# Six continuous-filter graph convolution layers, then three GIN layers with layer norms

A Trainium2 kernel in raw Bass, and a series of changes to it. Each change is traced through the code, then its result is given.

The kernel runs six edge-filter layers over 162 groups of 512 edges, in K passes of nine iterations of 18 groups, followed by three GIN layers between two layer norms. The sync queue loads indices, attributes and weights. The GPSIMD queue gathers `node_table` rows. The tensor engine does the products and the one-hot scatter into `ps_a`, the scalar engine does the activations and writes the table, and the vector engine does the elementwise work and adds 32-column windows into `aggT`. After each edge phase a node phase over five 512-column chunks updates `hT`, and `project` turns it into the next table. All engines are ordered by explicit semaphores: six per-slot ones for the edge pipeline, and single counters such as `h_done`, `proj_done` and `node_w_free` for the node phases.

## The inputs

The reference program's inputs, by name, type and shape:

~~~text
x: float32 [2500, 128]
src: int32 [82500]
dst: int32 [82500]
edge_attr_100: float32 [82500, 100]
edge_weight: float32 [82500]
L0_gnn_mlp_w1: float32 [6, 100, 128]
L0_gnn_mlp_b1: float32 [6, 128]
L0_gnn_mlp_w2: float32 [6, 128, 128]
L0_gnn_mlp_b2: float32 [6, 128]
L0_gnn_conv_w1: float32 [6, 128, 128]
L0_gnn_conv_w2: float32 [6, 128, 128]
L0_gnn_conv_b2: float32 [6, 128]
L0_gnn_lin_w: float32 [6, 128, 128]
L0_gnn_lin_b: float32 [6, 128]
L1_gnn_W1: float32 [3, 128, 128]
L1_gnn_b1: float32 [3, 128]
L1_gnn_W2: float32 [3, 128, 128]
L1_gnn_b2: float32 [3, 128]
L1_gnn_eps: float32 [3]
~~~

## The kernel

This version passes the check below.

~~~python
import concourse.bass as bass
from concourse import mybir
from contextlib import ExitStack
import math
P = 128
N = 2500
E = 82500
F = 128
G = 100
L0 = 6
L1 = 3
TPG = 4
GE = TPG * P
S = 6
U = 18
Q = U // S
NG = -(-E // GE)
NIT = NG // U
assert NG % U == 0 and U % S == 0
EP = NG * GE
WIN = 32
KMAX = N // WIN + 1
CH = 512
NCH = -(-N // CH)
NP = NCH * CH
START_MAX = N
NCOL = N + WIN
NB = NP // P
BG = NG // (L0 * NIT)
BT = BG * TPG
assert BG * L0 * NIT == NG and BG == Q
COUNT_MAX = 255
CUTOFF = 10.0
LN2 = math.log(2.0)
XCLAMP = 40.0
LN_EPS = 1e-5
EW_W1, EW_W2, EW_B1, EW_N = 0, F, 2 * F, 2 * F + 1
NW_CW2, NW_LIN, NW_NEXT, NW_CB2, NW_LB, NW_N = 0, F, 2 * F, 3 * F, 3 * F + 1, 3 * F + 2
GW_W1, GW_W2, GW_B1, GW_B2, GW_EPS, GW_N = 0, F, 2 * F, 2 * F + 1, 2 * F + 2, 2 * F + 3
COUNT_STEP = {1 + q + 2 * (q // TPG): q for q in range(BT)}
def gnn_program(nc, xT_d, src_d, srcc_d, dst_d, ew_d, attr_d, edge_w_d, b2_d, first_w_d, node_w_d, gin_w_d, ident_d, iota_d, out_d):
    f32, i32, bf16, i16 = mybir.dt.float32, mybir.dt.int32, mybir.dt.bfloat16, mybir.dt.int16
    ACT, ALU, AX = mybir.ActivationFunctionType, mybir.AluOpType, mybir.AxisListType
    RMAX = bass.bass_isa.ReduceOp.max
    table_d = nc.dram_tensor("node_table", [NP, F], f32, kind="Internal").ap()
    with ExitStack() as ctx:
        def sb(name, shape, dt=f32):
            return ctx.enter_context(nc.sbuf_tensor(name, shape, dt))
        def psum(name, n):
            return [ctx.enter_context(nc.psum_tensor(f"{name}{i}", [P, 512], f32)) for i in range(n)]
        def sem(name):
            return ctx.enter_context(nc.semaphore(name))
        def slot_sems(name, n=S):
            return [sem(f"{name}{i}") for i in range(n)]
        hT = sb("hT", [P, NP])
        aggT = sb("aggT", [P, NP])
        ident = sb("ident", [P, P])
        mean_mat = sb("mean_mat", [P, P])
        ones3 = sb("ones3", [3, P], bf16)
        iota = sb("iota", [P, NP], i16)
        half = sb("half", [P, 1])
        half_pi = sb("half_pi", [P, 1])
        eps_col = sb("eps_col", [P, 1])
        edge_w = sb("edge_w", [P, EW_N])
        b1_ln2 = sb("b1_ln2", [P, 1])
        b2_row = sb("b2_row", [1, F])
        b2_rest = sb("b2_rest", [1, 2, F])
        b2_flat = sb("b2_flat", [1, 3, F], bf16)
        b2_parts = sb("b2_parts", [3, GE], bf16)
        node_w = sb("node_w", [P, NW_N])
        cb2_ln2 = sb("cb2_ln2", [P, 1])
        gin_w = sb("gin_w", [P, GW_N])
        eps1 = sb("eps1", [P, 1])
        rel = sb("rel", [P, NG * TPG])
        cut = sb("cut", [P, NG * TPG])
        base_f = sb("base_f", [P, NG])
        base_i = sb("base_i", [P, NG], i32)
        span_max = sb("span_max", [P, 1])
        span_i = sb("span_i", [P, 1], i32)
        span_s = sb("span_s", [P, 1], i32)
        passes = sb("passes", [P, 1], i32)
        counts = sb("counts", [P, NB + 1, NCOL], bf16)
        src_f = sb("src_f", [P, NG * TPG])
        scratch = counts[:, :, :].rearrange("p b n -> p (b n)").bitcast(f32)
        dst_i, src_i, len_raw, len_mask = (scratch[:, i * NG * TPG:(i + 1) * NG * TPG] for i in range(4))
        dst_i, src_i = dst_i.bitcast(i32), src_i.bitcast(i32)
        ends, ends_all, span = (scratch[:, (4 * TPG + 2 * i) * NG:(4 * TPG + min(2 * i + 2, 5)) * NG] for i in range(3))
        ends, ends_all = (t.rearrange("p (a g) -> p a g", a=2) for t in (ends, ends_all))
        src_hot = sb("src_hot", [P, 2, NP], bf16)
        dst_hot = sb("dst_hot", [P, 2, WIN], bf16)
        ones_mat = sb("ones_mat", [P, P], bf16)
        rel_count = sb("rel_count", [P, BT])
        src_count = sb("src_count", [P, BT])
        most_edges = sb("most_edges", [P, 1])
        most_edges_i = sb("most_edges_i", [P, 1], i32)
        attr_buf = sb("attr_buf", [P, S, GE])
        attr = attr_buf[0:G]
        xT = attr_buf[:, 0:NCH, :].rearrange("p c n -> p (c n)")
        idx = sb("idx", [P, S, TPG], i32)
        rows = sb("rows", [P, S, GE])
        stage = rows[:, 0:NCH, :]
        rel_now = sb("rel_now", [P, U * TPG])
        cut_now = sb("cut_now", [P, U * TPG])
        win_now = sb("win_now", [P, WIN])
        xc = sb("xc", [P, 2, GE])
        first_w = xc[:, 1, 0:F]
        ex = sb("ex", [P, 2, GE])
        lg = sb("lg", [P, 2, GE])
        hid = sb("hid", [P, 3, GE])
        msg = sb("msg", [P, 3, GE])
        onehot = sb("onehot", [P, 3, TPG, WIN])
        msg_flat = msg[:, :, :].rearrange("p b n -> p (b n)").bitcast(bf16)
        hi, mid, lo = parts = [src_hot[:, 0, :], src_hot[:, 1, :], msg_flat[:, 0:NP]]
        ps_h, ps_w, ps_a = (psum(name, 2) for name in ("ps_h", "ps_w", "ps_a"))
        ps_pair = ctx.enter_context(nc.psum_tensor("ps_pair", [P, 1024], f32))
        ps_t = [ps_pair[:, 0:512], ps_pair[:, 512:1024]]
        ps_c = ps_pair[:, 0:(NB + 1) * WIN]
        dst_in, first_in, consts_in, consts_set = sem("dst_in"), sem("first_in"), sem("consts_in"), sem("consts_set")
        pre = sem("pre")
        ends_reduced, cosine_done, ready = sem("ends_reduced"), sem("cosine_done"), sem("ready")
        edge_w_in, node_w_in, gin_w_in = sem("edge_w_in"), sem("node_w_in"), sem("gin_w_in")
        b2_split, b2_in = sem("b2_split"), sem("b2_in")
        node_w_free, gin_w_free = sem("node_w_free"), sem("gin_w_free")
        b1_set, cb2_set, eps1_set = sem("b1_set"), sem("cb2_set"), sem("eps1_set")
        table_in = slot_sems("table_in", NCH)
        attr_in, idx_in, rows_in = slot_sems("attr_in"), slot_sems("idx_in"), slot_sems("rows_in")
        mm1_done, clamp_done, log_done, ssp_done = (slot_sems(s) for s in ("mm1_", "clamp_", "log_", "ssp_"))
        mm2_done, msg_done, hot_done, agg_done, add_done = (slot_sems(s) for s in
                                                            ("mm2_", "msg_", "hot_", "agg_", "add_"))
        exp_done = slot_sems("exp_")
        slices_set, win_set, count_slices = sem("slices_set"), sem("win_set"), sem("count_slices")
        tile_hot, tile_counted = slot_sems("tile_hot", TPG), slot_sems("tile_counted", TPG)
        count_added = sem("count_added")
        counts_ready = sem("counts_ready")
        hi_done, mid_done, lo_done, agg_sum, agg_in = (sem(s) for s in
            ("hi_done", "mid_done", "lo_done", "agg_sum", "agg_in"))
        proj_done, proj_copied = sem("proj_done"), sem("proj_copied")
        n_prod1, n_clamp, n_exp, n_act, n_ssp, n_prod2 = (sem(s) for s in
            ("n_prod1", "n_clamp", "n_exp", "n_act", "n_ssp", "n_prod2"))
        x_in = sem("x_in")
        h_done, agg_clear, z_done = sem("h_done"), sem("agg_clear"), sem("z_done")
        ln_sum, ln_mean, ln_dev, ln_sq, ln_var, ln_std, ln_inv, ln_done, ln_keep = (sem(s) for s in
            ("ln_sum", "ln_mean", "ln_dev", "ln_sq", "ln_var", "ln_std", "ln_inv", "ln_done", "ln_keep"))
        out_done = sem("out_done")
        gate = sem("gate")
        table_rows = table_d.rearrange("(c j p) f -> c p j f", j=CH // P, p=P)
        def load_passes(eng):
            eng.wait_ge(ready, 1)
            return eng.value_load(passes[0:1, 0:1], min_val=1, max_val=KMAX)
        class Uses:
            def __init__(self, eng, n):
                self.eng, self.n, self.regs = eng, n, {}
            def value(self, u, scale=1, prime=1):
                key = (u // S + prime, scale)
                if key not in self.regs:
                    self.regs[key] = self.eng.snap((self.n * Q + (key[0] + 1)) * scale)
                return self.regs[key]
            def wait(self, sems, u):
                self.eng.wait_ge(sems[u % S], self.value(u))
            def wait_count(self, sem, j):
                self.eng.wait_ge(sem, self.value(j * S))
            def wait_dma(self, sems, u, dmas=1):
                self.eng.wait_ge(sems[u % S], self.value(u, 16 * dmas, 0))
        def reached(c):
            return min(CH, NCOL - c * CH)
        def col(t, c):
            return t[:, c * CH:(c + 1) * CH]
        def load_most_edges(eng):
            eng.wait_ge(counts_ready, 1)
            return eng.value_load(most_edges_i[0:1, 0:1], min_val=0, max_val=COUNT_MAX + 1)
        block = ctx.enter_context(nc.Block())
        @block.sync
        def _(sp):
            sp.dma_start(dst_i, dst_d).then_inc(dst_in, 16)
            sp.dma_start(first_w, first_w_d).then_inc(first_in, 16)
            sp.dma_start(hT[:, :], xT_d).then_inc(first_in, 16)
            for t, s in ((len_raw, ew_d), (src_i, srcc_d), (ident, ident_d), (iota, iota_d)):
                sp.dma_start(t[:, :], s).then_inc(consts_in, 16)
            K = load_passes(sp)
            def edge_loads(layer, with_attr):
                with sp.Fori(0, K) as k:
                    with sp.Fori(0, NIT) as it:
                        uses = Uses(sp, layer * (K * NIT) + k * NIT + it)
                        for u in range(U):
                            g = it * U + u
                            uses.wait(msg_done, u - S)
                            sp.dma_start(idx[:, u % S, :], src_d[bass.ds(g, 1)].rearrange("a p t -> (a p) t")
                                         ).then_inc(idx_in[u % S], 16)
                            if with_attr:
                                uses.wait(mm1_done, u - S)
                                sp.dma_start(attr[:, u % S, :], attr_d[bass.ds(g, 1)].rearrange("a p t -> (a p) t")
                                             ).then_inc(attr_in[u % S], 16)
            with sp.Fori(0, L0) as layer:
                sp.wait_ge(add_done[(U - 1) % S], layer * (K * (NIT * Q)) + 1)
                sp.dma_start(edge_w[:, :], edge_w_d[bass.ds(layer, 1)].rearrange("a p t -> (a p) t")
                             ).then_inc(edge_w_in, 16)
                sp.dma_start(b2_row[:, :], b2_d[bass.ds(layer, 1)].rearrange("a p t -> (a p) t")
                             ).then_inc(edge_w_in, 16)
                sp.wait_ge(b2_split, layer * 5 + 5)
                for t in range(TPG):
                    sp.dma_start(b2_parts[:, t * F:(t + 1) * F], b2_flat[0:1, :, :]).then_inc(b2_in, 16)
                sp.wait_ge(node_w_free, layer + 1)
                sp.wait_ge(proj_done, layer * NCH + NCH)
                sp.dma_start(node_w[:, :], node_w_d[bass.ds(layer, 1)].rearrange("a p t -> (a p) t")
                             ).then_inc(node_w_in, 16)
                edge_loads(layer, True)
            sp.wait_ge(add_done[(U - 1) % S], L0 * (K * (NIT * Q)) + 1)
            sp.dma_start(xT, xT_d).then_inc(x_in, 16)
            most = load_most_edges(sp)
            with sp.Fori(0, L1) as g:
                sp.wait_ge(gin_w_free, g + 1)
                sp.dma_start(gin_w[:, :], gin_w_d[bass.ds(g, 1)].rearrange("a p t -> (a p) t")
                             ).then_inc(gin_w_in, 16)
                with sp.If(most > COUNT_MAX):
                    edge_loads(L0 + g, False)
        @block.gpsimd
        def _(pool):
            pool.memset(half_pi[:, :], math.pi / 2).then_inc(consts_set, 1)
            pool.memset(half[:, :], 0.5).then_inc(consts_set, 1)
            pool.memset(ones3[:, :], 1.0).then_inc(consts_set, 1)
            pool.memset(ones_mat[:, :], 1.0).then_inc(consts_set, 1)
            pool.memset(mean_mat[:, :], 1.0 / F).then_inc(consts_set, 1)
            pool.memset(eps_col[:, :], LN_EPS).then_inc(consts_set, 1)
            pool.wait_ge(pre, 3)
            pool.partition_all_reduce(ends_all[:, :, :].rearrange("p a g -> p (a g)"),
                                      ends[:, :, :].rearrange("p a g -> p (a g)"), P, RMAX).then_inc(ends_reduced, 1)
            K = load_passes(pool)
            def gather(layer, tables):
                for c in range(NCH):
                    pool.wait_ge(table_in[c], tables * 16)
                    pool.sem_inc(gate, 1)
                with pool.Fori(0, K) as k:
                    with pool.Fori(0, NIT) as it:
                        uses = Uses(pool, layer * (K * NIT) + k * NIT + it)
                        for u in range(U):
                            uses.wait_dma(idx_in, u)
                            uses.wait(msg_done, u - S)
                            pool.sem_inc(gate, 1)
                            for t in range(TPG):
                                pool.indirect_dma_start(
                                    out=rows[:, u % S, t * F:(t + 1) * F], out_offset=None, in_=table_d[:, :],
                                    in_offset=bass.IndirectOffsetOnAxis(ap=idx[:, u % S, t:t + 1], axis=0),
                                ).then_inc(rows_in[u % S], 16)
            with pool.Fori(0, L0) as layer:
                gather(layer, layer + 1)
            most = load_most_edges(pool)
            with pool.If(most > COUNT_MAX):
                with pool.Fori(L0, L0 + L1) as layer:
                    gather(layer, layer + 2)
        @block.tensor
        def _(pe):
            for s in mm1_done + mm2_done + agg_done + tile_counted:
                pe.sem_inc(s, 1)
            def project(c, m, copied):
                pe.wait_ge(proj_copied, copied)
                for j in range(CH // P):
                    mm = pe.matmul(ps_t[c % 2][:, j * P:(j + 1) * P], hT[:, c * CH + j * P:c * CH + (j + 1) * P],
                                   m, start=True, stop=True)
                mm.then_inc(proj_done, 1)
            pe.wait_ge(first_in, 32)
            for c in range(NCH):
                project(c, first_w, c + 1)
            pe.wait_ge(consts_in, 16 * 4)
            pe.wait_ge(consts_set, 6)
            K = load_passes(pe)
            def aggregate(uses, u, source):
                uses.wait(hot_done, u)
                uses.wait(add_done, u - 2)
                for t in range(TPG):
                    mm = pe.matmul(ps_a[u % 2][:, 0:WIN], source[:, t * F:(t + 1) * F], onehot[:, u % 3, t, :],
                                   start=(t == 0), stop=(t == TPG - 1))
                mm.then_inc(agg_done[u % S], 1)
            def count_tile(uses, q):
                j, t = q // TPG, q % TPG
                uses.wait_count(tile_hot[t], j)
                if t == 0:
                    uses.wait_count(count_added, j - 1)
                for b in range(NB + 1):
                    src_side = src_hot[:, q % 2, b * P:(b + 1) * P] if b < NB else ones_mat[:, :]
                    mm = pe.matmul(ps_c[:, b * WIN:(b + 1) * WIN], src_side, dst_hot[:, q % 2, :],
                                   start=(t == 0 and b % (512 // WIN) == 0), stop=(t == TPG - 1),
                                   skip_group_check=True)
                mm.then_inc(tile_counted[t], 1)
            with pe.Fori(0, L0) as layer:
                with pe.Fori(0, K) as k:
                    with pe.Fori(0, NIT) as it:
                        uses = Uses(pe, layer * (K * NIT) + k * NIT + it)
                        for i in range(U + 4):
                            if i == 0:
                                pe.wait_ge(edge_w_in, layer * 32 + 32)
                                pe.wait_ge(b2_in, layer * (16 * TPG) + 16 * TPG)
                            if i < U:
                                uses.wait_dma(attr_in, i)
                                uses.wait(ssp_done, i - 2)
                                pe.matmul(ps_h[i % 2][:, :], edge_w[0:G, EW_W1:EW_W1 + F], attr[:, i % S, :],
                                          start=True, stop=True).then_inc(mm1_done[i % S], 1)
                            u = i - 2
                            if 0 <= u < U:
                                uses.wait(ssp_done, u)
                                uses.wait(msg_done, u - 2)
                                pe.matmul(ps_w[u % 2][:, :], ones3[:, :], b2_parts[:, :], start=True, stop=False)
                                for t in range(TPG):
                                    mm = pe.matmul(ps_w[u % 2][:, t * F:(t + 1) * F], hid[:, u % 3, t * P:(t + 1) * P],
                                                   edge_w[:, EW_W2:EW_W2 + F], start=False, stop=(t == TPG - 1))
                                mm.then_inc(mm2_done[u % S], 1)
                            u = i - 4
                            if u >= 0:
                                uses.wait(msg_done, u)
                                aggregate(uses, u, msg[:, u % 3, :])
                            if i - 1 in COUNT_STEP:
                                count_tile(uses, COUNT_STEP[i - 1])
                pe.wait_ge(node_w_in, layer * 16 + 16)
                pe.wait_ge(add_done[(U - 1) % S], (layer + 1) * (K * (NIT * Q)) + 1)
                for c in range(NCH + 2):
                    if c < NCH:
                        if c >= 2:
                            pe.wait_ge(n_ssp, layer * NCH + c - 1)
                        pe.matmul(ps_h[c % 2][:, :], node_w[:, NW_CW2:NW_CW2 + F], col(aggT, c),
                                  start=True, stop=True).then_inc(n_prod1, 1)
                    d = c - 1
                    if 0 <= d < NCH:
                        pe.wait_ge(n_ssp, layer * NCH + d + 1)
                        if d >= 2:
                            pe.wait_ge(h_done, layer * NCH + d - 1)
                        pe.matmul(ps_w[d % 2][:, :], node_w[:, NW_LIN:NW_LIN + F], hid[:, d % 2, :],
                                  start=True, stop=True).then_inc(n_prod2, 1)
                    d = c - 2
                    if d >= 0:
                        pe.wait_ge(h_done, layer * NCH + d + 1)
                        project(d, node_w[:, NW_NEXT:NW_NEXT + F], layer * NCH + NCH + d + 1)
            def layer_norm(r):
                for c in range(NCH + 1):
                    if c < NCH:
                        pe.wait_ge(ln_sum, r * NCH + c + 1)
                        if c >= 2:
                            pe.wait_ge(ln_dev, r * NCH + c - 1)
                        pe.matmul(ps_h[c % 2][:, :], mean_mat[:, :], col(hT, c), start=True, stop=True
                                  ).then_inc(ln_mean, 1)
                    if c >= 1:
                        d = c - 1
                        pe.wait_ge(ln_sq, r * NCH + d + 1)
                        if d >= 2:
                            pe.wait_ge(ln_std, r * NCH + d - 1)
                        pe.matmul(ps_w[d % 2][:, :], mean_mat[:, :], lg[:, d % 2, :], start=True, stop=True
                                  ).then_inc(ln_var, 1)
            layer_norm(0)
            pe.wait_ge(ln_done, NCH)
            most = load_most_edges(pe)
            with pe.Fori(0, L1) as g:
                pe.wait_ge(gin_w_in, g * 16 + 16)
                for c in range(NCH):
                    pe.wait_ge(h_done, g * NCH + L0 * NCH)
                    project(c, ident[:, :], g * NCH + (L0 + 1) * NCH + c + 1)
                with pe.If(most > COUNT_MAX):
                    with pe.Fori(0, K) as k:
                        with pe.Fori(0, NIT) as it:
                            uses = Uses(pe, (g + L0) * (K * NIT) + k * NIT + it)
                            for u in range(U):
                                uses.wait_dma(rows_in, u, TPG)
                                aggregate(uses, u, rows[:, u % S, :])
                with pe.Else():
                    for c in range(NCH):
                        for r, done in enumerate((hi_done, mid_done, lo_done)):
                            for b in range(NB):
                                if c == 0 and b % (CH // P) == 0:
                                    pe.wait_ge(done, g * NCH + b // (CH // P) + 1)
                                if r == 0 and b == 0:
                                    if c < 2:
                                        pe.wait_ge(proj_copied, g * NCH + (L0 + 2) * NCH + 2)
                                    else:
                                        pe.wait_ge(agg_in, g * NCH + c - 1)
                                mm = pe.matmul(ps_t[c % 2][:, 0:reached(c)], parts[r][:, b * P:(b + 1) * P],
                                               counts[:, b, c * CH:c * CH + reached(c)],
                                               start=(r == 0 and b == 0), stop=(r == 2 and b == NB - 1))
                        mm.then_inc(agg_sum, 1)
                for c in range(NCH + 1):
                    if c < NCH:
                        pe.wait_ge(z_done, g * NCH + c + 1)
                        if c >= 2:
                            pe.wait_ge(n_act, (g + L0) * NCH + c - 1)
                        pe.matmul(ps_h[c % 2][:, :], gin_w[:, GW_W1:GW_W1 + F], xc[:, c % 2, :],
                                  start=True, stop=True).then_inc(n_prod1, 1)
                    if c >= 1:
                        d = c - 1
                        pe.wait_ge(n_act, (g + L0) * NCH + d + 1)
                        if d >= 2:
                            pe.wait_ge(h_done, (g + L0) * NCH + d - 1)
                        pe.matmul(ps_w[d % 2][:, :], gin_w[:, GW_W2:GW_W2 + F], hid[:, d % 2, :],
                                  start=True, stop=True).then_inc(n_prod2, 1)
            layer_norm(1)
            for c in range(NCH):
                pe.wait_ge(ln_done, NCH + c + 1)
                project(c, ident[:, :], (L0 + L1 + 1) * NCH + c + 1)
        @block.scalar
        def _(act):
            act.preload_act_table_set("natural_log_exp_and_others")
            act.sem_inc(proj_copied, 2)
            for s in exp_done + log_done:
                act.sem_inc(s, 1)
            def project(table, c):
                act.wait_ge(proj_done, table * NCH + c + 1)
                act.copy(stage[:, c, :], ps_t[c % 2]).then_inc(proj_copied, 1)
                act.wait_ge(proj_copied, table * NCH + c + 3)
                act.dma_start(table_rows[c], stage[:, c, :].rearrange("p (j f) -> p j f", f=F)
                              ).then_inc(table_in[c], 16)
            for c in range(NCH):
                project(0, c)
            act.wait_ge(consts_set, 6)
            act.wait_ge(pre, 4)
            act.activation(cut[:, :], cut[:, :], ACT.Sin, bias=half_pi[:, :], scale=-math.pi / CUTOFF
                           ).then_inc(cosine_done, 1)
            act.preload_act_table_set("natural_log_exp_and_others")
            K = load_passes(act)
            with act.Fori(0, L0) as layer:
                with act.Fori(0, K) as k:
                    with act.Fori(0, NIT) as it:
                        uses = Uses(act, layer * (K * NIT) + k * NIT + it)
                        for u in range(U):
                            uses.wait(clamp_done, u)
                            act.activation(ex[:, u % 2, :], xc[:, u % 2, :], ACT.Exp).then_inc(exp_done[u % S], 1)
                            uses.wait(exp_done, u)
                            act.activation(lg[:, u % 2, :], ex[:, u % 2, :], ACT.Ln, bias=half[:, :], scale=0.5
                                           ).then_inc(log_done[u % S], 1)
                for c in range(NCH + 2):
                    if c < NCH:
                        act.wait_ge(n_clamp, layer * NCH + c + 1)
                        act.activation(ex[:, c % 2, :], xc[:, c % 2, :], ACT.Exp).then_inc(n_exp, 1)
                        act.wait_ge(n_exp, layer * NCH + c + 1)
                        act.activation(lg[:, c % 2, :], ex[:, c % 2, :], ACT.Ln, bias=half[:, :], scale=0.5
                                       ).then_inc(n_act, 1)
                    if c >= 2:
                        project(layer + 1, c - 2)
            for c in range(NCH):
                act.wait_ge(table_in[c], 16 * (L0 + 1))
            def layer_norm(r):
                for c in range(NCH + 1):
                    if c < NCH:
                        act.wait_ge(ln_dev, r * NCH + c + 1)
                        if c >= 2:
                            act.wait_ge(ln_var, r * NCH + c - 1)
                        act.activation(lg[:, c % 2, :], col(hT, c), ACT.Square).then_inc(ln_sq, 1)
                    if c >= 1:
                        d = c - 1
                        act.wait_ge(ln_var, r * NCH + d + 1)
                        if d >= 2:
                            act.wait_ge(ln_done, r * NCH + d - 1)
                        act.activation(ex[:, d % 2, :], ps_w[d % 2][:, :], ACT.Sqrt, bias=eps_col[:, :]
                                       ).then_inc(ln_std, 1)
            layer_norm(0)
            most = load_most_edges(act)
            with act.Fori(0, L1) as g:
                with act.If(most > COUNT_MAX):
                    for c in range(NCH):
                        project(g + (L0 + 1), c)
                    act.sem_inc(agg_in, NCH)
                with act.Else():
                    for c in range(NCH + 1):
                        if c < NCH:
                            act.wait_ge(proj_done, (g + (L0 + 1)) * NCH + c + 1)
                            act.copy(col(hi, c), ps_t[c % 2]).then_inc(hi_done, 1)
                        if c >= 1:
                            act.wait_ge(proj_copied, (g + (L0 + 1)) * NCH + c + 2)
                            act.copy(col(mid, c - 1), stage[:, c - 1, :]).then_inc(mid_done, 1)
                    act.wait_ge(agg_clear, g + (L0 + 1))
                    for c in range(NCH):
                        act.wait_ge(agg_sum, g * NCH + c + 1)
                        act.copy(aggT[:, c * CH:c * CH + reached(c)], ps_t[c % 2][:, 0:reached(c)]
                                 ).then_inc(agg_in, 1)
                act.wait_ge(gin_w_in, g * 16 + 16)
                for c in range(NCH):
                    act.wait_ge(n_prod1, (g + L0) * NCH + c + 1)
                    if c >= 2:
                        act.wait_ge(n_prod2, (g + L0) * NCH + c - 1)
                    act.activation(hid[:, c % 2, :], ps_h[c % 2][:, :], ACT.Relu,
                                   bias=gin_w[:, GW_B1:GW_B1 + 1]).then_inc(n_act, 1)
            layer_norm(1)
            for c in range(NCH):
                done = (L0 + L1 + 1) * NCH + c
                act.wait_ge(proj_done, done + 1)
                act.copy(stage[:, c, :], ps_t[c % 2]).then_inc(proj_copied, 1)
                act.wait_ge(proj_copied, done + 3)
                full = min((N - c * CH) // P, CH // P)
                act.dma_start(out_d[c * CH:c * CH + full * P, :].rearrange("(j p) f -> p j f", p=P),
                              stage[:, c, 0:full * F].rearrange("p (j f) -> p j f", f=F)).then_inc(out_done, 16)
                rest = min(N - c * CH, CH) - full * P
                if rest:
                    act.dma_start(out_d[c * CH + full * P:N, :], stage[0:rest, c, full * F:(full + 1) * F]
                                  ).then_inc(out_done, 16)
            act.wait_ge(out_done, 16 * (NCH + (1 if N % P else 0)))
        @block.vector
        def _(dve):
            for s in clamp_done + ssp_done + msg_done + hot_done + add_done + tile_hot + [count_added]:
                dve.sem_inc(s, 1)
            dve.sem_inc(node_w_free, 1)
            dve.sem_inc(gin_w_free, 1)
            dve.wait_ge(dst_in, 16)
            dst_f = rel
            dve.tensor_copy(dst_f[:, :], dst_i).then_inc(pre, 1)
            dve.wait_ge(pre, 1)
            grouped = dst_f[:, :].rearrange("p (g t) -> p g t", t=TPG)
            dve.tensor_reduce(base_f[:, :], grouped, AX.X, ALU.min)
            dve.tensor_reduce(ends[:, 1, :], grouped, AX.X, ALU.max).then_inc(pre, 1)
            dve.wait_ge(pre, 2)
            dve.tensor_scalar(ends[:, 0, :], base_f[:, :], -1.0, None, ALU.mult).then_inc(pre, 1)
            dve.wait_ge(consts_in, 16 * 4)
            dve.tensor_scalar(cut[:, :], len_raw, 0.0, CUTOFF, ALU.max, ALU.min).then_inc(pre, 1)
            dve.tensor_scalar(len_mask, len_raw, 0.0, None, ALU.is_ge).then_inc(pre, 1)
            dve.tensor_copy(src_f[:, :], src_i).then_inc(pre, 1)
            dve.wait_ge(ends_reduced, 1)
            dve.tensor_scalar(base_f[:, :], ends_all[:, 0, :], -1.0, None, ALU.mult).then_inc(pre, 1)
            dve.tensor_tensor(span, ends_all[:, 0, :], ends_all[:, 1, :], ALU.add).then_inc(pre, 1)
            dve.wait_ge(pre, 8)
            dve.tensor_reduce(span_max[:, :], span, AX.X, ALU.max).then_inc(pre, 1)
            dve.wait_ge(pre, 9)
            dve.tensor_copy(span_i[:, :], span_max[:, :]).then_inc(pre, 1)
            dve.wait_ge(pre, 10)
            dve.tensor_scalar(span_s[:, :], span_i[:, :], WIN.bit_length() - 1, None, ALU.arith_shift_right
                              ).then_inc(pre, 1)
            dve.wait_ge(pre, 11)
            dve.tensor_scalar(passes[:, :], span_s[:, :], 1.0, None, ALU.add).then_inc(pre, 1)
            dve.wait_ge(pre, 12)
            dve.sem_inc(ready, 1)
            dve.tensor_tensor(grouped, grouped, base_f[:, :].unsqueeze(2).broadcast_to([P, NG, TPG]),
                              ALU.subtract).then_inc(pre, 1)
            dve.scalar_tensor_tensor(out=len_raw, in0=len_raw, scalar=CUTOFF, in1=len_mask,
                                     op0=ALU.is_le, op1=ALU.mult).then_inc(pre, 1)
            dve.wait_ge(cosine_done, 1)
            dve.tensor_scalar(cut[:, :], cut[:, :], 1.0, 0.5, ALU.add, ALU.mult).then_inc(pre, 1)
            dve.wait_ge(pre, 15)
            dve.tensor_tensor(cut[:, :], cut[:, :], len_raw, ALU.mult).then_inc(pre, 1)
            dve.memset(aggT[:, :], 0.0).then_inc(agg_clear, 1)
            dve.wait_ge(pre, 16)
            dve.memset(scratch, 0.0).then_inc(pre, 1)
            dve.wait_ge(pre, 17)
            K = load_passes(dve)
            def one_hot(u, factor):
                for t in range(TPG):
                    j = u * TPG + t
                    if factor:
                        op = dve.tensor_scalar(onehot[:, u % 3, t, :], win_now[:, :], rel_now[:, j:j + 1],
                                               cut_now[:, j:j + 1], ALU.is_equal, ALU.mult)
                    else:
                        op = dve.tensor_scalar(onehot[:, u % 3, t, :], win_now[:, :], rel_now[:, j:j + 1],
                                               None, ALU.is_equal)
                op.then_inc(hot_done[u % S], 1)
            def add_window(uses, u, it):
                start = dve.value_load(base_i[0:1, bass.ds(it * U + u, 1)], min_val=0, max_val=START_MAX)
                window = aggT[:, bass.ds(start, WIN)]
                uses.wait(agg_done, u)
                uses.wait(add_done, u - 1)
                dve.tensor_tensor(window, window, ps_a[u % 2][:, 0:WIN], ALU.add).then_inc(add_done[u % S], 1)
            def window_starts(k, turn):
                dve.tensor_copy(win_now[:, :], iota[:, bass.ds(k * WIN, WIN)]).then_inc(win_set, 1)
                dve.wait_ge(win_set, turn * 2 + 1)
                dve.tensor_scalar(base_i[:, :], base_f[:, :], win_now[:, 0:1], float(START_MAX), ALU.add, ALU.min
                                  ).then_inc(win_set, 1)
            def count_slices_now(b, n):
                dve.tensor_copy(rel_count[:, :], rel[:, bass.ds(b * BT, BT)]).then_inc(count_slices, 1)
                dve.tensor_copy(src_count[:, :], src_f[:, bass.ds(b * BT, BT)]).then_inc(count_slices, 1)
                dve.wait_ge(count_slices, n * 2 + 2)
            def count_hot(uses, q):
                before = q - 2
                uses.wait_count(tile_counted[before % TPG], before // TPG)
                dve.tensor_scalar(dst_hot[:, q % 2, :], win_now[:, :], rel_count[:, q:q + 1], None, ALU.is_equal)
                dve.tensor_scalar(src_hot[:, q % 2, :], iota[:, :], src_count[:, q:q + 1], None, ALU.is_equal
                                  ).then_inc(tile_hot[q % TPG], 1)
            def add_counts(uses, j, b):
                start = dve.value_load(base_i[0:1, bass.ds(b * BG + j, 1)], min_val=0, max_val=START_MAX)
                window = counts[:, :, bass.ds(start, WIN)]
                uses.wait_count(tile_counted[TPG - 1], j)
                uses.wait_count(count_added, j - 1)
                dve.tensor_tensor(window, window, ps_c.rearrange("p (b w) -> p b w", w=WIN), ALU.add
                                  ).then_inc(count_added, 1)
            def iteration_slices(it, n):
                dve.tensor_copy(rel_now[:, :], rel[:, bass.ds(it * (U * TPG), U * TPG)]).then_inc(slices_set, 1)
                dve.tensor_copy(cut_now[:, :], cut[:, bass.ds(it * (U * TPG), U * TPG)]).then_inc(slices_set, 1)
                dve.wait_ge(slices_set, n * 2 + 2)
            with dve.Fori(0, L0) as layer:
                dve.wait_ge(edge_w_in, layer * 32 + 32)
                dve.tensor_scalar(b1_ln2[:, :], edge_w[:, EW_B1:EW_B1 + 1], -LN2, None, ALU.add).then_inc(b1_set, 1)
                for r in range(3):
                    rest = b2_row[:, :] if r == 0 else b2_rest[:, r - 1, :]
                    dve.tensor_copy(b2_flat[:, r, :], rest).then_inc(b2_split, 1)
                    if r < 2:
                        dve.wait_ge(b2_split, layer * 5 + 2 * r + 1)
                        dve.tensor_tensor(b2_rest[:, r, :], rest, b2_flat[:, r, :], ALU.subtract).then_inc(b2_split, 1)
                        dve.wait_ge(b2_split, layer * 5 + 2 * r + 2)
                with dve.Fori(0, K) as k:
                    dve.wait_ge(b1_set, layer + 1)
                    dve.wait_ge(agg_clear, layer + 1)
                    window_starts(k, layer * K + k)
                    with dve.Fori(0, NIT) as it:
                        n = dve.snap(layer * (K * NIT) + k * NIT + it)
                        dve.wait_ge(win_set, (layer * K + k) * 2 + 2)
                        uses = Uses(dve, n)
                        iteration_slices(it, n)
                        counted = dve.snap(layer * NIT + it)
                        count_slices_now(counted, n)
                        for i in range(U + 5):
                            if i < U:
                                uses.wait(mm1_done, i)
                                dve.tensor_scalar(xc[:, i % 2, :], ps_h[i % 2][:, :], edge_w[:, EW_B1:EW_B1 + 1],
                                                  XCLAMP, ALU.add, ALU.min).then_inc(clamp_done[i % S], 1)
                            u = i - 1
                            if 0 <= u < U:
                                uses.wait(log_done, u)
                                dve.scalar_tensor_tensor(out=hid[:, u % 3, :], in0=ps_h[u % 2][:, :],
                                                         scalar=b1_ln2[:, :], in1=lg[:, u % 2, :],
                                                         op0=ALU.add, op1=ALU.max).then_inc(ssp_done[u % S], 1)
                            u = i - 3
                            if 0 <= u < U:
                                one_hot(u, True)
                                uses.wait(mm2_done, u)
                                uses.wait_dma(rows_in, u, TPG)
                                dve.tensor_tensor(msg[:, u % 3, :], ps_w[u % 2][:, :], rows[:, u % S, :], ALU.mult
                                                  ).then_inc(msg_done[u % S], 1)
                            if i >= 5:
                                add_window(uses, i - 5, it)
                            if i in COUNT_STEP:
                                count_hot(uses, COUNT_STEP[i])
                            if i - 2 in COUNT_STEP and COUNT_STEP[i - 2] % TPG == TPG - 1:
                                add_counts(uses, COUNT_STEP[i - 2] // TPG, counted)
                dve.wait_ge(node_w_in, layer * 16 + 16)
                dve.tensor_scalar(cb2_ln2[:, :], node_w[:, NW_CB2:NW_CB2 + 1], -LN2, None, ALU.add
                                  ).then_inc(cb2_set, 1)
                dve.wait_ge(cb2_set, layer + 1)
                for c in range(NCH + 2):
                    if c < NCH:
                        dve.wait_ge(n_prod1, layer * NCH + c + 1)
                        dve.tensor_scalar(xc[:, c % 2, :], ps_h[c % 2][:, :], node_w[:, NW_CB2:NW_CB2 + 1],
                                          XCLAMP, ALU.add, ALU.min).then_inc(n_clamp, 1)
                    if 1 <= c <= NCH:
                        d = c - 1
                        dve.wait_ge(n_act, layer * NCH + d + 1)
                        dve.scalar_tensor_tensor(out=hid[:, d % 2, :], in0=ps_h[d % 2][:, :], scalar=cb2_ln2[:, :],
                                                 in1=lg[:, d % 2, :], op0=ALU.add, op1=ALU.max).then_inc(n_ssp, 1)
                    if c >= 2:
                        d = c - 2
                        dve.wait_ge(n_prod2, layer * NCH + d + 1)
                        dve.scalar_tensor_tensor(out=col(hT, d), in0=ps_w[d % 2][:, :],
                                                 scalar=node_w[:, NW_LB:NW_LB + 1], in1=col(hT, d),
                                                 op0=ALU.add, op1=ALU.add).then_inc(h_done, 1)
                dve.wait_ge(h_done, layer * NCH + NCH)
                dve.sem_inc(node_w_free, 1)
                dve.memset(aggT[:, :], 0.0).then_inc(agg_clear, 1)
            def layer_norm(r, keep):
                for c in range(NCH):
                    dve.tensor_tensor(col(hT, c), col(hT, c), col(xT, c), ALU.add).then_inc(ln_sum, 1)
                for c in range(NCH + 2):
                    if c < NCH:
                        dve.wait_ge(ln_mean, r * NCH + c + 1)
                        dve.tensor_tensor(col(hT, c), col(hT, c), ps_h[c % 2][:, :], ALU.subtract
                                          ).then_inc(ln_dev, 1)
                    if c >= 2:
                        d = c - 2
                        dve.wait_ge(ln_std, r * NCH + d + 1)
                        dve.reciprocal(ex[:, d % 2, :], ex[:, d % 2, :]).then_inc(ln_inv, 1)
                        dve.wait_ge(ln_inv, r * NCH + d + 1)
                        dve.tensor_tensor(col(hT, d), col(hT, d), ex[:, d % 2, :], ALU.mult).then_inc(ln_done, 1)
                        if keep:
                            dve.wait_ge(ln_done, r * NCH + d + 1)
                            dve.tensor_copy(col(xT, d), col(hT, d)).then_inc(ln_keep, 1)
            uses = Uses(dve, L0 * (K * NIT))
            uses.wait_count(count_added, -1)
            dve.tensor_reduce(most_edges[:, :], counts[:, NB, 0:N], AX.X, ALU.max).then_inc(pre, 1)
            dve.wait_ge(pre, 18)
            dve.tensor_scalar(most_edges_i[:, :], most_edges[:, :], float(COUNT_MAX + 1), None, ALU.min
                              ).then_inc(counts_ready, 1)
            dve.wait_ge(x_in, 16)
            dve.wait_ge(proj_done, (L0 + 1) * NCH)
            layer_norm(0, True)
            dve.wait_ge(ln_keep, NCH)
            most = load_most_edges(dve)
            with dve.Fori(0, L1) as g:
                dve.wait_ge(gin_w_in, g * 16 + 16)
                dve.tensor_scalar(eps1[:, :], gin_w[:, GW_EPS:GW_EPS + 1], 1.0, None, ALU.add).then_inc(eps1_set, 1)
                with dve.If(most > COUNT_MAX):
                    with dve.Fori(0, K) as k:
                        dve.wait_ge(eps1_set, g + 1)
                        dve.wait_ge(agg_clear, g + (L0 + 1))
                        window_starts(k, (g + L0) * K + k)
                        with dve.Fori(0, NIT) as it:
                            n = dve.snap((g + L0) * (K * NIT) + k * NIT + it)
                            dve.wait_ge(win_set, ((g + L0) * K + k) * 2 + 2)
                            uses = Uses(dve, n)
                            iteration_slices(it, n)
                            for i in range(U + 1):
                                if i < U:
                                    one_hot(i, False)
                                if i >= 1:
                                    add_window(uses, i - 1, it)
                                    dve.sem_inc(msg_done[(i - 1) % S], 1)
                with dve.Else():
                    for c in range(NCH + 1):
                        if c < NCH:
                            dve.wait_ge(hi_done, g * NCH + c + 1)
                            dve.tensor_tensor(stage[:, c, :], ps_t[c % 2], col(hi, c), ALU.subtract
                                              ).then_inc(proj_copied, 1)
                        if c >= 1:
                            dve.wait_ge(mid_done, g * NCH + c)
                            dve.tensor_tensor(col(lo, c - 1), stage[:, c - 1, :],
                                              col(mid, c - 1), ALU.subtract).then_inc(lo_done, 1)
                for c in range(NCH + 2):
                    if c < NCH:
                        dve.wait_ge(eps1_set, g + 1)
                        dve.wait_ge(agg_in, g * NCH + c + 1)
                        if c >= 2:
                            dve.wait_ge(n_prod1, (g + L0) * NCH + c - 1)
                        dve.scalar_tensor_tensor(out=xc[:, c % 2, :], in0=col(hT, c), scalar=eps1[:, :],
                                                 in1=col(aggT, c), op0=ALU.mult, op1=ALU.add).then_inc(z_done, 1)
                    if c >= 2:
                        d = c - 2
                        dve.wait_ge(n_prod2, (g + L0) * NCH + d + 1)
                        dve.tensor_scalar(col(hT, d), ps_w[d % 2][:, :], gin_w[:, GW_B2:GW_B2 + 1], None, ALU.add
                                          ).then_inc(h_done, 1)
                dve.wait_ge(h_done, (g + L0 + 1) * NCH)
                dve.sem_inc(gin_w_free, 1)
                dve.memset(aggT[:, :], 0.0).then_inc(agg_clear, 1)
            layer_norm(1, False)
def kernel(x, src, dst, edge_attr_100, edge_weight, L0_gnn_mlp_w1, L0_gnn_mlp_b1, L0_gnn_mlp_w2, L0_gnn_mlp_b2,
           L0_gnn_conv_w1, L0_gnn_conv_w2, L0_gnn_conv_b2, L0_gnn_lin_w, L0_gnn_lin_b,
           L1_gnn_W1, L1_gnn_b1, L1_gnn_W2, L1_gnn_b2, L1_gnn_eps):
    import numpy as np
    import concourse.bacc as bacc
    from concourse.bass_utils import run_bass_kernel_spmd
    def arr(a):
        return np.asarray(a)
    def padded(a, n, value=0):
        return np.concatenate([a, np.full((n - a.shape[0],) + a.shape[1:], value, a.dtype)])
    def by_column(a):
        return np.ascontiguousarray(a.reshape(NG * TPG, P).T)
    xT = np.ascontiguousarray(padded(arr(x), NP).T)
    src_g = np.ascontiguousarray(padded(arr(src), EP).reshape(NG, TPG, P).transpose(0, 2, 1))
    src_c = by_column(padded(arr(src), EP))
    dst_c = by_column(padded(arr(dst), EP, N))
    ew_c = by_column(padded(arr(edge_weight), EP))
    attr = np.ascontiguousarray(padded(arr(edge_attr_100), EP).reshape(NG, GE, G).transpose(0, 2, 1))
    w1 = np.zeros((L0, P, F), np.float32)
    w1[:, :G] = arr(L0_gnn_mlp_w1)
    edge_w = np.concatenate([w1, arr(L0_gnn_mlp_w2), arr(L0_gnn_mlp_b1)[:, :, None]], axis=2)
    first_w = np.ascontiguousarray(arr(L0_gnn_conv_w1)[0])
    next_w = np.roll(arr(L0_gnn_conv_w1), -1, axis=0)
    b2_row = np.ascontiguousarray(arr(L0_gnn_mlp_b2)[:, None, :])
    node_w = np.concatenate([arr(L0_gnn_conv_w2), arr(L0_gnn_lin_w), next_w, arr(L0_gnn_conv_b2)[:, :, None],
                             arr(L0_gnn_lin_b)[:, :, None]], axis=2)
    eps = np.ascontiguousarray(np.broadcast_to(arr(L1_gnn_eps)[:, None, None], (L1, P, 1)))
    gin_w = np.concatenate([arr(L1_gnn_W1), arr(L1_gnn_W2), arr(L1_gnn_b1)[:, :, None],
                            arr(L1_gnn_b2)[:, :, None], eps], axis=2)
    ident = np.eye(P, dtype=np.float32)
    iota = np.ascontiguousarray(np.broadcast_to(np.arange(NP, dtype=np.int16), (P, NP)))
    nc = bacc.Bacc("TRN2", target_bir_lowering=False, num_devices=1)
    arrays, args = {}, []
    for name, a in (("xT", xT), ("src", src_g), ("src_by_column", src_c), ("dst", dst_c), ("edge_len", ew_c), ("attr", attr),
                    ("edge_w", edge_w), ("b2_row", b2_row), ("first_w", first_w), ("node_w", node_w), ("gin_w", gin_w),
                    ("ident", ident), ("iota", iota)):
        arrays[f"in_{name}"] = a
        args.append(nc.dram_tensor(f"in_{name}", a.shape, mybir.dt.from_np(a.dtype), kind="ExternalInput").ap())
    out = nc.dram_tensor("out", (N, F), mybir.dt.float32, kind="ExternalOutput").ap()
    gnn_program(nc, *args, out)
    return run_bass_kernel_spmd(nc, [arrays], core_ids=[0]).results[0]["out"]
~~~

## The check

Each version is built for the chip and then run in the instruction-level simulator with its race detector on. The run must end, and the outputs must be finite and agree with the reference within bounds. A version can fail by a data race (a PSUM bank conflict among them), a semaphore race, a deadlock, NaN or inf, wrong values, a read of memory that it has not written, or a refusal by the build. The simulator fills memory that was never written with NaN and refuses most reads of bytes that still belong to an earlier tile.

## Change 1, to the kernel above

~~~diff
--- before.py
+++ after.py
@@ -282,13 +282,12 @@
                                    skip_group_check=True)
                 mm.then_inc(tile_counted[t], 1)
             with pe.Fori(0, L0) as layer:
+                pe.wait_ge(edge_w_in, layer * 32 + 32)
+                pe.wait_ge(b2_in, layer * (16 * TPG) + 16 * TPG)
                 with pe.Fori(0, K) as k:
                     with pe.Fori(0, NIT) as it:
                         uses = Uses(pe, layer * (K * NIT) + k * NIT + it)
                         for i in range(U + 4):
-                            if i == 0:
-                                pe.wait_ge(edge_w_in, layer * 32 + 32)
-                                pe.wait_ge(b2_in, layer * (16 * TPG) + 16 * TPG)
                             if i < U:
                                 uses.wait_dma(attr_in, i)
                                 uses.wait(ssp_done, i - 2)
~~~

The change moves the tensor engine's waits on `edge_w_in` and `b2_in` from the first step of every iteration to once per layer, before the `K` loop. Two things are to be checked: whether no DMA writes `edge_w` or `b2_parts` between that wait and the layer's last matmul reading them, and whether the loads behind both semaphores need nothing that the tensor engine issues after the wait.

The DMAs into `edge_w`, `b2_row` and `b2_parts` stand only at the top of the sync engine's layer body, behind `sp.wait_ge(add_done[(U - 1) % S], layer * (K * (NIT * Q)) + 1)`. `add_done[5]` is seeded with 1 and rises at `u` = 5, 11 and 17, so 27 times a pass. The next layer's threshold counts this layer's last `add_window`, which waits for the matmuls issued at `i` = 21. The last reads of `edge_w` and `b2_parts` are issued at `i` = 19, and matmuls complete in program order (the Trainium skill, "TensorE: Matmul & The Clock Gate"). One wait per layer covers every iteration.

A layer adds 2 × 16 to `edge_w_in` and 4 × 16 to `b2_in`, so the thresholds 32 and 64 per layer mean that all has landed. The `edge_w` load needs `add_done` from earlier layers, or the seed. The `b2_parts` load needs five `b2_split` increments, which the vector engine makes before its `K` loop. The latest tensor-engine work it needs to get there is the previous node phase's `n_prod1` and `n_prod2`, or in layer 0 the first projections, all issued ahead of the moved waits. No circle forms.

Verdict: it passes the check.

Result: the version passed the check.

## Change 2, to the kernel above

~~~diff
--- before.py
+++ after.py
@@ -328,6 +328,7 @@
                     if d >= 0:
                         pe.wait_ge(h_done, layer * NCH + d + 1)
                         project(d, node_w[:, NW_NEXT:NW_NEXT + F], layer * NCH + NCH + d + 1)
+                pe.sem_inc(node_w_free, 1)
             def layer_norm(r):
                 for c in range(NCH + 1):
                     if c < NCH:
~~~

The change adds a tensor-engine increment of `node_w_free` at the end of each layer, beside the vector engine's. Two things are to be checked: whether the sync engine's `node_w` load still follows every read of the previous layer's `node_w` with the threshold kept at `layer + 1`, and whether `node_w_free` has a well-defined value at each wait when two engines increment it.

At layer l the sync engine still executes `sp.wait_ge(proj_done, layer * NCH + NCH)` directly before the `node_w` load. That asks for 5l + 5: five first projections and five for each finished layer. Each increment sits on the last matmul of `project`, and matmuls complete in program order, so layer l − 1's reads of `NW_CW2`, `NW_LIN` and `NW_NEXT` are over. Its `project(4)` waited for `h_done` at 5l, which the vector engine raises with its last `NW_LB` read, after its `NW_CB2` reads. The load therefore follows all reads, whatever `node_w_free` says.

Before that the sync engine has passed `sp.wait_ge(b2_split, layer * 5 + 5)`. The vector engine raises `b2_split` to this only inside layer l, so its seed of 1 and its l later increments are already in: l + 1, the threshold itself. The tensor engine has added l − 1 or l for l ≥ 1, and nothing for l = 0, since its first increment follows `node_w_in`. The total is 2l or 2l + 1, or 1 in layer 0. Nothing decrements it, so the wait passes with either value.

Verdict: it passes the check.

Result: the version passed the check.

## Change 3, on top of change 1

~~~diff
--- before.py
+++ after.py
@@ -120,7 +120,7 @@
         ends_reduced, cosine_done, ready = sem("ends_reduced"), sem("cosine_done"), sem("ready")
         edge_w_in, node_w_in, gin_w_in = sem("edge_w_in"), sem("node_w_in"), sem("gin_w_in")
         b2_split, b2_in = sem("b2_split"), sem("b2_in")
-        node_w_free, gin_w_free = sem("node_w_free"), sem("gin_w_free")
+        edge_w_free, node_w_free, gin_w_free = sem("edge_w_free"), sem("node_w_free"), sem("gin_w_free")
         b1_set, cb2_set, eps1_set = sem("b1_set"), sem("cb2_set"), sem("eps1_set")
         table_in = slot_sems("table_in", NCH)
         attr_in, idx_in, rows_in = slot_sems("attr_in"), slot_sems("idx_in"), slot_sems("rows_in")
@@ -191,7 +191,7 @@
                                 sp.dma_start(attr[:, u % S, :], attr_d[bass.ds(g, 1)].rearrange("a p t -> (a p) t")
                                              ).then_inc(attr_in[u % S], 16)
             with sp.Fori(0, L0) as layer:
-                sp.wait_ge(add_done[(U - 1) % S], layer * (K * (NIT * Q)) + 1)
+                sp.wait_ge(edge_w_free, layer + 1)
                 sp.dma_start(edge_w[:, :], edge_w_d[bass.ds(layer, 1)].rearrange("a p t -> (a p) t")
                              ).then_inc(edge_w_in, 16)
                 sp.dma_start(b2_row[:, :], b2_d[bass.ds(layer, 1)].rearrange("a p t -> (a p) t")
@@ -199,12 +199,11 @@
                 sp.wait_ge(b2_split, layer * 5 + 5)
                 for t in range(TPG):
                     sp.dma_start(b2_parts[:, t * F:(t + 1) * F], b2_flat[0:1, :, :]).then_inc(b2_in, 16)
-                sp.wait_ge(node_w_free, layer + 1)
-                sp.wait_ge(proj_done, layer * NCH + NCH)
+                sp.wait_ge(node_w_free, layer * 2 + 2)
                 sp.dma_start(node_w[:, :], node_w_d[bass.ds(layer, 1)].rearrange("a p t -> (a p) t")
                              ).then_inc(node_w_in, 16)
                 edge_loads(layer, True)
-            sp.wait_ge(add_done[(U - 1) % S], L0 * (K * (NIT * Q)) + 1)
+            sp.wait_ge(edge_w_free, L0 + 1)
             sp.dma_start(xT, xT_d).then_inc(x_in, 16)
             most = load_most_edges(sp)
             with sp.Fori(0, L1) as g:
@@ -249,6 +248,9 @@
                     gather(layer, layer + 2)
         @block.tensor
         def _(pe):
+            pe.sem_inc(edge_w_free, 1)
+            pe.sem_inc(node_w_free, 2)
+            pe.sem_inc(gin_w_free, 1)
             for s in mm1_done + mm2_done + agg_done + tile_counted:
                 pe.sem_inc(s, 1)
             def project(c, m, copied):
@@ -308,6 +310,7 @@
                                 aggregate(uses, u, msg[:, u % 3, :])
                             if i - 1 in COUNT_STEP:
                                 count_tile(uses, COUNT_STEP[i - 1])
+                pe.sem_inc(edge_w_free, 1)
                 pe.wait_ge(node_w_in, layer * 16 + 16)
                 pe.wait_ge(add_done[(U - 1) % S], (layer + 1) * (K * (NIT * Q)) + 1)
                 for c in range(NCH + 2):
@@ -327,6 +330,7 @@
                     if d >= 0:
                         pe.wait_ge(h_done, layer * NCH + d + 1)
                         project(d, node_w[:, NW_NEXT:NW_NEXT + F], layer * NCH + NCH + d + 1)
+                pe.sem_inc(node_w_free, 1)
             def layer_norm(r):
                 for c in range(NCH + 1):
                     if c < NCH:
@@ -490,8 +494,6 @@
         def _(dve):
             for s in clamp_done + ssp_done + msg_done + hot_done + add_done + tile_hot + [count_added]:
                 dve.sem_inc(s, 1)
-            dve.sem_inc(node_w_free, 1)
-            dve.sem_inc(gin_w_free, 1)
             dve.wait_ge(dst_in, 16)
             dst_f = rel
             dve.tensor_copy(dst_f[:, :], dst_i).then_inc(pre, 1)
@@ -666,7 +668,6 @@
             dve.tensor_scalar(most_edges_i[:, :], most_edges[:, :], float(COUNT_MAX + 1), None, ALU.min
                               ).then_inc(counts_ready, 1)
             dve.wait_ge(x_in, 16)
-            dve.wait_ge(proj_done, (L0 + 1) * NCH)
             layer_norm(0, True)
             dve.wait_ge(ln_keep, NCH)
             most = load_most_edges(dve)
~~~

The change guards the weight and `xT` loads with tensor-engine increments of `edge_w_free` and `node_w_free`, and drops the `proj_done` waits on the sync and vector engines. Two things are to be checked: whether the last `project` matmuls have finished reading `node_w` when `node_w_free` lets its load start, and whether the last layer's `project` has finished reading `hT` before `layer_norm(0, True)` writes it.

`node_w_free` is seeded with 2. Layer 0 adds one from the vector engine and one from the tensor engine, giving 4, the threshold `layer * 2 + 2` of layer 1. The vector increment follows `h_done` of chunk 4, so it covers the tensor engine up to the `n_prod2` matmul at `c` = 5. After that matmul come `project(3)` and, at `c` = 6, `project(4)`: eight matmuls that read `node_w[:, NW_NEXT:NW_NEXT + F]`.

Of what the load awaits, only `pe.sem_inc(node_w_free, 1)` stands behind those eight. The Trainium skill, "PSUM — Partial Sum Buffer", says that a sequencer instruction waits for earlier instructions to be dispatched, not completed. With `proj_done` no longer awaited, layer 1's DMA can overwrite `node_w` while the last matmul of `project(4)` still reads it: a data race.

`layer_norm(0, True)` holds a second fault. Its `x_in` follows `edge_w_free`, which is raised before layer 5's node phase, and the vector engine's own waits on tensor work end at `n_prod2`, so `hT` chunks 3 and 4 may still be being read. The `node_w` race is met first, five layers earlier.

Verdict: it fails with a data race.

Result: the version failed with a data race.

~~~text
RaceCondition: Single-core race (core 0)
WRITE(node_w) without proper synchronization with prior op READ(node_w) which is PE instruction #3938, but this WRITE is only synchronized with PE instructions through #3930. The current op is SDMA packets on HWDGE queue of SP (qSPDynamicHW) engines 0,1,2,3,4,5,6,7,8,9,10,11,12,13,14,15 (#344 on engine 0).
Prior Instruction I-2072 :  PE Matmult out=[dt.float32@ps_pair_set+384:[[1024, 128], [1, 128]]] in=[dt.float32@node_w_set+256:[[386, 128], [1, 128]], dt.float32@hT_set+2432:[[2560, 128], [1, 128]]] start_tensor_calc=True stop_tensor_calc=True tile_size=(128, 128) tile_position=(0, 0)  update:S[proj_done]++1
[cut]
~~~

## Change 4, to the kernel above

~~~diff
--- before.py
+++ after.py
@@ -667,7 +667,6 @@
             dve.tensor_scalar(most_edges_i[:, :], most_edges[:, :], float(COUNT_MAX + 1), None, ALU.min
                               ).then_inc(counts_ready, 1)
             dve.wait_ge(x_in, 16)
-            dve.wait_ge(proj_done, (L0 + 1) * NCH)
             layer_norm(0, True)
             dve.wait_ge(ln_keep, NCH)
             most = load_most_edges(dve)
~~~

The change removes the vector engine's wait on `proj_done` ahead of `layer_norm(0, True)`. Two things are to be checked: whether the last layer's `project` matmuls have read every column of `hT` before the `ln_sum` additions write it, and whether the vector engine's later writes of `stage` stay ordered behind the `node_table` DMAs that read it.

In layer 5 the vector engine's last wait on tensor work is `n_prod2` at 30, for chunk 4. The tensor engine issues that matmul at `c` = 5, then `project(3)`, and `project(4)` at `c` = 6. Matmuls complete in program order (the Trainium skill, "TensorE: Matmul & The Clock Gate"), so `project(0)` to `project(2)` are finished: 5 + 25 + 3 = 33 increments of `proj_done`, where the projections through layer 5 make 35. `x_in` adds nothing, because the `xT` load waits for `add_done`, reached before the node phase. `h_done` at 30 is the vector engine's own count.

The `ln_sum` additions on chunks 0 to 2 are therefore ordered. The one on chunk 3 writes `hT` columns 1536 to 2047, which `project(3)` reads. Its matmuls follow the `n_prod2` matmul, and no wait of the vector engine covers them, so they may still be reading while the vector engine adds. This is a data race on `hT`.

The `stage` writes are ordered. The scalar engine passes `table_in[c]` at 16 × 7 before any `hi_done` increment, and the vector engine's subtraction into `stage` waits for `hi_done`.

Verdict: it fails with a data race.

Result: the version failed with a data race.

~~~text
RaceCondition: Single-core race (core 0)
WRITE(hT) without proper synchronization with prior op READ(hT) which is PE instruction #23521, but this WRITE is only synchronized with PE instructions through #23520.
Prior Instruction I-2066 :  PE Matmult wait:S[proj_copied]>=R[PE_tmp_2063] out=[dt.float32@ps_pair_set+512:[[1024, 128], [1, 128]]] in=[dt.float32@node_w_set+256:[[386, 128], [1, 128]], dt.float32@hT_set+1536:[[2560, 128], [1, 128]]] start_tensor_calc=True stop_tensor_calc=True tile_size=(128, 128) tile_position=(0, 0) 
Current Instruction I-4211 : DVE TensorTensor out=[dt.float32@hT_set+1536:[[2560, 128], [1, 512]]] in=[dt.float32@hT_set+1536:[[2560, 128], [1, 512]], dt.float32@attr_buf_set+1536:[[3072, 128], [1, 512]]] op=AluOpType.add  update:S[ln_sum]++1
~~~

## Change 5, on top of change 2

~~~diff
--- before.py
+++ after.py
@@ -120,7 +120,7 @@
         ends_reduced, cosine_done, ready = sem("ends_reduced"), sem("cosine_done"), sem("ready")
         edge_w_in, node_w_in, gin_w_in = sem("edge_w_in"), sem("node_w_in"), sem("gin_w_in")
         b2_split, b2_in = sem("b2_split"), sem("b2_in")
-        node_w_free, gin_w_free = sem("node_w_free"), sem("gin_w_free")
+        edge_w_free, node_w_free, gin_w_free = sem("edge_w_free"), sem("node_w_free"), sem("gin_w_free")
         b1_set, cb2_set, eps1_set = sem("b1_set"), sem("cb2_set"), sem("eps1_set")
         table_in = slot_sems("table_in", NCH)
         attr_in, idx_in, rows_in = slot_sems("attr_in"), slot_sems("idx_in"), slot_sems("rows_in")
@@ -204,7 +204,7 @@
                 sp.dma_start(node_w[:, :], node_w_d[bass.ds(layer, 1)].rearrange("a p t -> (a p) t")
                              ).then_inc(node_w_in, 16)
                 edge_loads(layer, True)
-            sp.wait_ge(add_done[(U - 1) % S], L0 * (K * (NIT * Q)) + 1)
+            sp.wait_ge(edge_w_free, L0 + 1)
             sp.dma_start(xT, xT_d).then_inc(x_in, 16)
             most = load_most_edges(sp)
             with sp.Fori(0, L1) as g:
@@ -249,6 +249,9 @@
                     gather(layer, layer + 2)
         @block.tensor
         def _(pe):
+            pe.sem_inc(edge_w_free, 1)
+            pe.sem_inc(node_w_free, 2)
+            pe.sem_inc(gin_w_free, 1)
             for s in mm1_done + mm2_done + agg_done + tile_counted:
                 pe.sem_inc(s, 1)
             def project(c, m, copied):
@@ -309,6 +312,7 @@
                                 aggregate(uses, u, msg[:, u % 3, :])
                             if i - 1 in COUNT_STEP:
                                 count_tile(uses, COUNT_STEP[i - 1])
+                pe.sem_inc(edge_w_free, 1)
                 pe.wait_ge(node_w_in, layer * 16 + 16)
                 pe.wait_ge(add_done[(U - 1) % S], (layer + 1) * (K * (NIT * Q)) + 1)
                 for c in range(NCH + 2):
@@ -492,8 +496,6 @@
         def _(dve):
             for s in clamp_done + ssp_done + msg_done + hot_done + add_done + tile_hot + [count_added]:
                 dve.sem_inc(s, 1)
-            dve.sem_inc(node_w_free, 1)
-            dve.sem_inc(gin_w_free, 1)
             dve.wait_ge(dst_in, 16)
             dst_f = rel
             dve.tensor_copy(dst_f[:, :], dst_i).then_inc(pre, 1)
@@ -668,7 +670,6 @@
             dve.tensor_scalar(most_edges_i[:, :], most_edges[:, :], float(COUNT_MAX + 1), None, ALU.min
                               ).then_inc(counts_ready, 1)
             dve.wait_ge(x_in, 16)
-            dve.wait_ge(proj_done, (L0 + 1) * NCH)
             layer_norm(0, True)
             dve.wait_ge(ln_keep, NCH)
             most = load_most_edges(dve)
~~~

The change gates the `xT` load on a new `edge_w_free`, moves the initial `node_w_free` and `gin_w_free` increments to the tensor engine, and drops the vector engine's `proj_done` wait. Two things are to be checked: whether each `node_w` load follows all earlier reads with `node_w_free` starting at 2 against `layer + 1`, and whether `project` has finished reading `hT` before `layer_norm(0, True)` writes it.

With a tensor-engine seed of 2, `node_w_free` meets `layer + 1` at layers 0 and 1 before any layer increment, so it holds nothing back there. The next line, `sp.wait_ge(proj_done, layer * NCH + NCH)`, does. At layer l it needs 5l + 5, so `project(4)` of layer l − 1 has completed, and with it all earlier matmuls on `node_w`. That `project(4)` waited for `h_done` at 5l, which follows the vector engine's reads of `NW_CB2` and `NW_LB`. The load is ordered.

`layer_norm(0, True)` now stands directly behind the `x_in` wait. The `xT` load waits for `edge_w_free` at 7: the seed of 1 and six increments, the sixth made after layer 5's edge loop and before its node phase. The vector engine's own last wait on tensor work is `n_prod2` at 30. The tensor engine issues that matmul at `c` = 5, ahead of `project(3)` and `project(4)`.

Only 33 of the 35 `proj_done` increments are thus certain. The addition on chunk 3 writes `hT` columns from 1536 while the first matmul of `project(3)` may still have to read them: a data race.

Verdict: it fails with a data race.

Result: the version failed with a data race.

~~~text
RaceCondition: Single-core race (core 0)
WRITE(hT) without proper synchronization with prior op READ(hT) which is PE instruction #23521, but this WRITE is only synchronized with PE instructions through #23520.
Prior Instruction I-2064 :  PE Matmult wait:S[proj_copied]>=R[PE_tmp_2061] out=[dt.float32@ps_pair_set+512:[[1024, 128], [1, 128]]] in=[dt.float32@node_w_set+256:[[386, 128], [1, 128]], dt.float32@hT_set+1536:[[2560, 128], [1, 128]]] start_tensor_calc=True stop_tensor_calc=True tile_size=(128, 128) tile_position=(0, 0) 
Current Instruction I-4208 : DVE TensorTensor out=[dt.float32@hT_set+1536:[[2560, 128], [1, 512]]] in=[dt.float32@hT_set+1536:[[2560, 128], [1, 512]], dt.float32@attr_buf_set+1536:[[3072, 128], [1, 512]]] op=AluOpType.add  update:S[ln_sum]++1
~~~
